# A change to a kernel

A Trainium2 kernel in raw Bass. Each change is traced through the code before it is run; then its result is given, and at the end why.

## The kernel

This version passes the check below. Parts that the changes do not touch are left out, as marked.

~~~python
from contextlib import ExitStack
import numpy as np
import concourse.bass as bass
from concourse import mybir
F32 = mybir.dt.float32
BF16 = mybir.dt.bfloat16
I32 = mybir.dt.int32
AX_X = mybir.AxisListType.X
ALU = mybir.AluOpType
ACT = mybir.ActivationFunctionType
P = 128
H = 128
# ... lines 13 to 15 left out
NT = -(-N // P)
NP = NT * P
N_ET = -(-E // P)
STEPS = N_ET + NT - 1
SC = -(-STEPS // P)
# ... lines 21 to 23 left out
SLOT = 264
# ... lines 25 to 32 left out
REGS = 8
# ... lines 34 to 51 left out
STAGES = {
    "l0": ("turn", "copy", "first", "relu", "second", "residual", *LN1, "affine", *LN2, *NORM2, "table"),
    "l1a": (*NORM0, "scale", "turn", "copy", "first", "bias", *NORM1, "relu", "hturn", *NORM2, "table", "hcopy",
            "second", "residual"),
    "l1b": (*NORM0, "scale", "load", "turn", "copy", "first", "bias", *NORM1, "residual", *LN1, "xturn", "xcopy",
            "parts", "table"),
    "l2": ("present", "turn", "copy", "first", "relu", "second", "residual", *LN1, "xturn", "xcopy", "parts", "table"),
    "l3": ("residual", *LN1, "store"),
}
LAYERS = tuple(STAGES)
PIECES = ("hi", "rest", "mid", "lo")
REGULAR = {
    "l0": ("turn", "copy", "first", "relu", "second", "residual", *LN1, "affine", *LN2, *NORM2, "table", *PIECES),
    "l1a": ("xturn", "xcopy", *NORM0, "scale", "turn", "copy", "first", "bias", *NORM1, "relu", "hturn", *NORM2, "table",
            "hi", "hcopy", "rest", "second", "mid", "residual", "lo"),
    "l1b": STAGES["l1b"],
    "l2": STAGES["l2"],
    "l3": STAGES["l3"],
}
DENSE = ("l0", "l1a", "l1b")
POS = 7
HALF = 4 * POS
REC_STEP, REC = 4, 64
WIN_EDGES = REC - REC_STEP + 1
PAIRS = NP // 4
# ... lines 77 to 86 stand in the diff
    def up(self):
        self.n += 1
        return 1
class Kit:
    pass
def gtiles(g):
    return range(START[g], START[g + 1])
def gslice(g):
    return slice(START[g], START[g + 1])
def wide(ap, c):
    return ap.rearrange("p (t c) -> p t c", c=c)
def spread(bias, n, c):
    return bias[:, 0:c].unsqueeze(1).to_broadcast([P, n, c])
def before_group(g):
    return g - 2 if g == NG - 1 else g - 1
def banks_of(g):
    return {NG - 2: (4, 5), NG - 1: (6, 7)}.get(g, (4, 5, 6, 7))
def low(g):
    return banks_of(g)[:len(banks_of(g)) // 2]
def high(g):
    return banks_of(g)[len(banks_of(g)) // 2:]
def region(buf, g, width, half=0):
    words = GMAX * H2 // (2 if g >= NG - 2 else 1)
    at0 = (words if g == NG - 1 else 0) + half * words // 2
# ... lines 111 to 138 left out
    due, tail, at = {}, [], 0
# ... lines 140 to 163 left out
class Plan:
    def __init__(self, k, layer, regular):
# ... lines 166 to 168 left out
        self.before = LAYERS[:LAYERS.index(layer)]
# ... lines 170 to 175 left out
        self.freed = k.sem("l0_freed") if layer == "l0" else self.summed
    def sem(self, stage):
        return self.k.sem(f"stage_{stage}")
# ... lines 179 to 193 left out
OUTPUTS = {"l0": ("l1a",), "l1a": ("l1b", "h1wr1"), "l1b": ("l2",), "l2": ("l3",)}
DENSE_OUTPUTS = {"l0": (), "l1a": ("h1wr1",), "l1b": ("l2", "nodes")}
# ... lines 196 to 200 left out
def place(s, banks, cols):
    return banks[s // PAIR % len(banks)][:, s % PAIR * H2:s % PAIR * H2 + cols]
def tensor_step(k, p, s, cols, n_banks, newest_ready):
    T = k.nc.tensor
# ... lines 205 to 217 left out
def vector_one_hots(k, p, s, locs):
    V, n = k.nc.vector, min(OH_BATCH, STEPS - s)
    if s + n > OH_RING:
        V.wait_ge(p.product, s + n - OH_RING)
    V.tensor_tensor(k.OH[:, s % OH_RING:s % OH_RING + n, :], k.IOTA.unsqueeze(1).to_broadcast([P, n, P]),
                    locs[:, s:s + n].unsqueeze(2).to_broadcast([P, n, P]), ALU.is_equal).then_inc(p.hot, 1)
def vector_add(k, p, s, cols, n_banks):
    V = k.nc.vector
# ... lines 226 to 231 left out
    dst = k.ACC[:, bass.ds(V.snap(k.ve_regs[s % REGS], min_val=0, max_val=(NT - 1) * SLOT), cols)]
    V.tensor_tensor(dst, dst, place(s, k.bank[:n_banks], cols), ALU.add).then_inc(p.added, 1)
# ... lines 234 to 248 left out
def gather(k, p, i, table, width, at=0):
# ... lines 250 to 252 left out
def turn(k, g, src, width, banks, sem):
    n = 0
    for j in gtiles(g):
        for b in range(width // P):
            t = k.nc.tensor.transpose(k.bank[banks[n // 4]][:, n % 4 * P:(n % 4 + 1) * P],
# ... lines 258 to 260 left out
def copy_out(k, g, dst, width, banks, sem):
    for b, lo in enumerate(range(0, GROUPS[g] * width, 512)):
        m = min(512, GROUPS[g] * width - lo)
        t = k.nc.scalar.copy(region(dst, g, width)[:, lo:lo + m], k.bank[banks[b]][:, 0:m])
    t.then_inc(sem, 1)
def copy_aux(k, g, banks, sem, dst=None):
    dst = k.AUX3[:, gslice(g), :] if dst is None else dst
    for b, q, n in parts(g, 4):
        t = k.nc.scalar.copy(dst[:, q:q + n, :], wide(k.bank[banks[b]][:, 0:n * P], P))
    t.then_inc(sem, 1)
def products(k, g, left, right, width, banks, sem):
    per = 512 // width
    for q in range(GROUPS[g]):
        for i, block in enumerate(left(q)):
            t = k.nc.tensor.matmul(k.bank[banks[q // per]][:, q % per * width:(q % per + 1) * width], block, right[i],
                                   start=i == 0, stop=i == len(right) - 1)
    t.then_inc(sem, 1)
def relu_bias(k, g, bias, sem):
    for b, q, n in parts(g, 4):
        t = k.nc.scalar.activation(region(k.HT, g, P)[:, q * P:(q + n) * P], k.bank[high(g)[b]][:, 0:n * P], ACT.Relu,
# ... lines 281 to 283 left out
    V, at0 = k.nc.vector, GMAX // 2 if g == NG - 1 else 0
# ... lines 285 to 293 left out
def vector_invert(k, p, g, stage):
    V = k.nc.vector
    V.reciprocal(k.RSTD[:, gslice(g)], k.RSTD[:, gslice(g)]).then_inc(k.order.sem, k.order.up())
    V.wait_ge(k.order.sem, k.order.n)
    V.scalar_tensor_tensor(k.NMR[:, gslice(g)], k.MV[:, gslice(g), 0], -1.0, k.RSTD[:, gslice(g)], ALU.mult,
                           ALU.mult).then_inc(p.sem(stage), 1)
def scalar_normalise(k, p, g, src, dst, stage):
    for j in gtiles(g):
        t = k.nc.scalar.activation(dst(j), src(j), ACT.Identity, bias=k.NMR[:, j:j + 1], scale=k.RSTD[:, j:j + 1])
    t.then_inc(p.sem(stage), 1)
def scalar_squares(k, p, g, which, src, width, stage):
    A, n = k.nc.scalar, k.junk
# ... lines 306 to 323 left out
def vector_h_norm(k, conv, g):
    V, o = k.nc.vector, k.order
    V.tensor_tensor(k.HN[:, conv, gslice(g)], k.SS[:, 2, gslice(g)], k.RN[:, 2, gslice(g)],
                    ALU.mult).then_inc(o.sem, o.up())
    V.wait_ge(o.sem, o.n)
    V.tensor_scalar(k.HN[:, conv, gslice(g)], k.HN[:, conv, gslice(g)], k.scal[:, 1 + conv:2 + conv], None,
                    ALU.mult).then_inc(o.sem, o.up())
def vector_scale(k, p, g, rows, conv, stage):
    V, o = k.nc.vector, k.order
    V.tensor_tensor(k.RN[:, 0, gslice(g)], k.RN[:, 0, gslice(g)], k.HN[:, conv, gslice(g)],
                    ALU.mult).then_inc(o.sem, o.up())
    V.wait_ge(o.sem, o.n)
    for j in gtiles(g):
        t = V.tensor_scalar(rows(j), rows(j), k.RN[:, 0, j:j + 1], None, ALU.mult)
    t.then_inc(p.sem(stage), 1)
def vector_normed_rows(k, p, g, src, dst, stage):
    for j in gtiles(g):
        t = k.nc.vector.tensor_scalar(dst(j), src(j), k.RN[:, 2, j:j + 1], None, ALU.mult)
    t.then_inc(p.sem(stage), 1)
def store(k, p, what, g, dst, src):
    if g >= 2:
        k.nc.sync.wait_ge(*p.stored(what, g - 2))
    k.nc.sync.dma_start(dst, src).then_inc(p.stored(what, g)[0], 16)
def tensor_l0(k, p):
    T = k.nc.tensor
    def node(stage, g):
# ... lines 350 to 354 left out
        elif stage == "first":
            T.wait_ge(*p.at("copy", g))
            for b, q, n in parts(g, 4):
                t = T.matmul(k.bank[high(g)[b]][:, 0:n * P], k.w1t0[:], region(k.ZT, g, P)[:, q * P:(q + n) * P],
# ... lines 359 to 372 left out
def vector_l0(k, p):
    V, o = k.nc.vector, k.order
    def node(stage, g):
        if stage == "residual":
            V.wait_ge(*p.at("second", g))
            V.wait_ge(k.sem("l0_aux_set"), NG)
            for b, q, n in parts(g, 4):
                v = k.AUX3[:, START[g] + q:START[g] + q + n, :]
                t = V.tensor_tensor(v, wide(k.bank[low(g)[b]][:, 0:n * H], H), v, ALU.add)
# ... lines 382 to 388 left out
        elif stage == "affine":
            v = k.AUX3[:, gslice(g), :]
            V.wait_ge(*p.at("normalise", g))
            V.tensor_tensor(v, v, spread(k.gam, GROUPS[g], H), ALU.mult).then_inc(o.sem, o.up())
# ... lines 393 to 429 left out
def scalar_l0(k, p):
    A = k.nc.scalar
    def node(stage, g):
        if stage == "copy":
# ... lines 434 to 464 left out
def gpsimd_l0(k, p):
    gpsimd_gathers(k, p, k.tab["l0"], H, 0)
# ... lines 467 to 470 left out
def tensor_l1a(k, p):
    T = k.nc.tensor
    def node(stage, g):
# ... lines 474 to 476 left out
        elif stage == "first":
            T.wait_ge(*p.at("copy", g))
# ... lines 479 to 497 left out
def vector_l1a(k, p):
    V = k.nc.vector
    def node(stage, g):
# ... lines 501 to 509 left out
        elif stage == "bias":
            V.wait_ge(*p.at("first", g))
            for b, q, n in parts(g, 2):
                j = START[g] + q
                t = V.tensor_tensor(k.ACC3[:, j:j + n, 0:H2], wide(k.bank[banks_of(g)[b]][:, 0:n * H2], H2),
# ... lines 515 to 533 left out
        elif stage == "residual":
# ... lines 535 to 537 left out
            for b, q, n in parts(g, 4):
                t = V.tensor_tensor(wide(region(k.HT, g, H)[:, q * H:(q + n) * H], H),
                                    wide(k.bank[low(g)[b]][:, 0:n * H], H), spread(k.bl1, n, H), ALU.add)
# ... lines 541 to 549 left out
def scalar_l1a(k, p):
    A = k.nc.scalar
    def node(stage, g):
# ... lines 553 to 560 left out
        elif stage == "copy":
# ... lines 562 to 593 left out
def sync_l1a(k, p):
    S = k.nc.sync
    for stage, g in [p.due[s] for s in sorted(p.due)] + p.tail:
# ... lines 597 to 599 left out
        elif stage == "residual":
            S.wait_ge(*p.at("residual", g))
            store(k, p, "h1wr1", g, table_rows(k.aux1, g), wide(region(k.HT, g, H), H))
def tensor_l1b(k, p):
    T = k.nc.tensor
    def node(stage, g):
# ... lines 606 to 608 left out
        elif stage == "first":
            T.wait_ge(*p.at("copy", g))
            products(k, g, lambda q: blocks(k.ZT, g, q, 2), [k.wl1[:, 0, :], k.wl1[:, 1, :]], H, low(g), p.sem(stage))
        elif stage == "xturn":
            T.wait_ge(*p.at("normalise", g))
            turn(k, g, k.xt, H, high(g), p.sem(stage))
# ... lines 615 to 624 left out
def vector_l1b(k, p):
    V = k.nc.vector
    def node(stage, g):
# ... lines 628 to 636 left out
        elif stage == "bias":
            V.wait_ge(*p.at("first", g))
            V.wait_ge(k.sem(f"load_h1wr1_{g % 2}"), 16 * (g // 2 + 1))
            for b, q, n in parts(g, 4):
                rows = k.rows3(g)[:, q:q + n, :]
                t = V.tensor_tensor(rows, wide(k.bank[low(g)[b]][:, 0:n * H], H), rows, ALU.add)
# ... lines 643 to 649 left out
        elif stage == "residual":
            V.wait_ge(*p.at("inverse1", g))
            for j in gtiles(g):
                t = V.scalar_tensor_tensor(k.row3(j), k.row3(j), k.RN[:, 1, j:j + 1], k.xt(j), ALU.mult, ALU.add)
# ... lines 654 to 660 left out
        elif stage == "table":
# ... lines 662 to 664 left out
            for b, q, n in parts(g, 2):
                j = START[g] + q
                both = wide(k.bank[banks_of(g)[b]][:, 0:n * H2], H2)
# ... lines 668 to 678 left out
def scalar_l1b(k, p):
    A = k.nc.scalar
    def node(stage, g):
# ... lines 682 to 689 left out
        elif stage == "copy":
# ... lines 691 to 704 left out
        elif stage == "xcopy":
            A.wait_ge(*p.at("xturn", g))
            copy_aux(k, g, high(g), p.sem(stage))
# ... lines 708 to 725 left out
def tensor_l2(k, p):
    T = k.nc.tensor
    def node(stage, g):
# ... lines 729 to 731 left out
        elif stage == "first":
            T.wait_ge(*p.at("copy", g))
            for b, q, n in parts(g, 4):
                o = k.bank[high(g)[b]][:, 0:n * P]
# ... lines 736 to 741 left out
        elif stage == "xturn":
            T.wait_ge(*p.at("normalise", g))
            turn(k, g, k.xt, H, high(g), p.sem(stage))
# ... lines 745 to 781 left out
def vector_l2(k, p):
    V, o = k.nc.vector, k.order
    def node(stage, g):
        if stage == "present":
# ... lines 786 to 788 left out
            for j in gtiles(g):
                t = V.tensor_scalar(k.ACC3[:, j, 0:H], k.ACC3[:, j, 0:H], k.ACC3[:, j, H:H + 1], None, ALU.mult)
            t.then_inc(p.sem(stage), 1)
        elif stage == "residual":
            V.wait_ge(*p.at("second", g))
            for b, q, n in parts(g, 4):
                V.tensor_tensor(k.ACC3[:, START[g] + q:START[g] + q + n, 0:H], wide(k.bank[low(g)[b]][:, 0:n * H], H),
# ... lines 796 to 805 left out
        elif stage == "table":
# ... lines 807 to 809 left out
            rows = wide(region(k.HT, g, H2), H2)
            for b, q, n in parts(g, 2):
                t = V.tensor_tensor(rows[:, q:q + n, :], wide(k.bank[banks_of(g)[b]][:, 0:n * H2], H2),
# ... lines 813 to 819 left out
    def message(i):
        if i < N_ET:
            V.wait_ge(*p.landed(i))
            rows = k.RG3[:, i % RING, UP:UP + H]
            V.scalar_tensor_tensor(rows, k.ww[:], k.WEIGHT[:, i:i + 1], rows, ALU.mult,
# ... lines 825 to 854 left out
def scalar_l2(k, p):
    A = k.nc.scalar
    def node(stage, g):
        if stage == "copy":
# ... lines 859 to 871 left out
        elif stage == "xcopy":
            A.wait_ge(*p.at("xturn", g))
            copy_aux(k, g, high(g), p.sem(stage))
# ... lines 875 to 879 left out
    for c in range(NCH):
# ... lines 881 to 887 left out
        A.copy(k.RG3[:, slot:slot + n, 0:H], wide(k.bank[BACK][:, 0:n * P], P)).then_inc(k.sem("l2_back_copied"), 1)
# ... lines 889 to 900 left out
def sync_l2(k, p):
# ... lines 902 to 906 left out
    def table(g):
        S.wait_ge(*p.at("table", g))
        store(k, p, "l3", g, table_rows(k.tab["l3"], g, 2), wide(region(k.HT, g, H2), H2))
    def load_mask(c):
        if c >= 2:
            S.wait_ge(k.sem("l2_scanned"), c - 1)
        S.dma_start(k.MASK[:, c % 2, :], k.mask_dram[0:1, c * 512:(c + 1) * 512].to_broadcast([P, 512])).then_inc(
# ... lines 914 to 929 left out
    T = k.nc.tensor
# ... lines 931 to 936 left out
def vector_l3(k, p):
    V = k.nc.vector
# ... lines 939 to 951 left out
    for g in range(NG):
        V.wait_ge(k.sem("l3_self"), g + 1)
        for b, q, n in parts(g, 4):
            j = START[g] + q
            t = V.tensor_tensor(k.ACC3[:, j:j + n, 0:H], wide(k.bank[k.pairs[g % 2][b]][:, 0:n * H], H),
# ... lines 957 to 968 left out
    A = k.nc.scalar
# ... lines 970 to 994 left out
LAYER_PROGRAMS = {
    "l0": (tensor_l0, vector_l0, scalar_l0, gpsimd_l0, sync_l0),
# ... lines 997 to 1001 left out
WINDOW_CHUNKS = ((0, 16), (16, SETS))
PIECE_CHUNKS = [(t, min(t + 4, NT)) for t in range(0, NT, 4)]
def tensor_windows(k):
    T = k.nc.tensor
    for c in range(SC):
        T.wait_ge(k.sem("win_compared"), c + 1)
        for s in range(SETS):
# ... lines 1009 to 1011 left out
    for cc in range(0, SETS // 2, 4):
        last = min(cc + 4, SETS // 2)
        T.wait_ge(k.sem("win_keyed"), 1 if 2 * last <= WINDOW_CHUNKS[0][1] else 2)
        if cc:
            T.wait_ge(k.sem("win_copied"), cc // 4)
        for pairs in range(cc, last):
            at = slice((pairs - cc) * P, (pairs - cc + 1) * P)
            T.matmul(k.bank[6][:, at], k.KW[:, 2 * pairs:2 * pairs + 2, :].rearrange("p h e -> p (h e)"), k.IDB,
                     start=True, stop=True)
            t = T.matmul(k.bank[7][:, at], k.SW[:, 2 * pairs:2 * pairs + 2, :].rearrange("p h e -> p (h e)"), k.IDB,
                         start=True, stop=True)
        t.then_inc(k.sem("win_turned"), 1)
def vector_windows(k):
    V, o = k.nc.vector, k.order
    def settled():
        V.wait_ge(o.sem, o.n)
    V.tensor_copy(k.FIRSTW[:], k.DROWS[:, :, 0]).then_inc(o.sem, o.up())
    V.tensor_copy(k.IDB, k.IDENT)
    V.memset(k.ones_b[:], 1.0)
    V.wait_ge(k.load_windows.sem, k.load_windows.n)
    settled()
    for c in range(SC):
# ... lines 1034 to 1040 stand in the diff
    V.tensor_scalar(k.WTK[:], k.WTK[:], -1.0, 0.0, ALU.add, ALU.max).then_inc(o.sem, o.up())
    settled()
    V.tensor_copy(k.WTKI[:], k.WTK[:]).then_inc(k.sem("win_boundary"), 1)
    for n, (a, b) in enumerate(WINDOW_CHUNKS):
        less = k.LTW[:, 0:(b - a) * P].rearrange("p (s e) -> p s e", e=P)
        V.wait_ge(k.sem(f"win_rows_{n}"), 16 * (b - a))
        V.tensor_tensor(less, k.BRW[:, a:b, :], k.THR[:, a:b].unsqueeze(2).to_broadcast([P, b - a, P]),
                        ALU.is_lt).then_inc(o.sem, o.up())
        settled()
        V.tensor_reduce(k.WCNT[:, a:b], less, AX_X, ALU.add).then_inc(o.sem, o.up())
        settled()
        V.scalar_tensor_tensor(k.WCNT[:, a:b], k.WTK[:, a:b], float(P), k.WCNT[:, a:b], ALU.mult,
                               ALU.add).then_inc(o.sem, o.up())
        settled()
        V.tensor_copy(k.WSTI[:, a:b], k.WCNT[:, a:b]).then_inc(o.sem, o.up())
        settled()
        V.tensor_scalar(k.WSTI[:, a:b], k.WSTI[:, a:b], 2, None, ALU.logical_shift_right).then_inc(k.sem("win_starts"), 1)
# ... lines 1058 to 1071 stand in the diff
                               ALU.add).then_inc(k.sem("win_keyed"), 1)
        if n + 1 < len(WINDOW_CHUNKS):
            V.wait_ge(k.sem("win_keyed"), n + 1)
def scalar_windows(k):
    A = k.nc.scalar
    def middle(i):
        a, b = PIECE_CHUNKS[i]
        A.wait_ge(k.sem("x_rest"), i + 1)
        A.copy(k.XP0[:, a:b, 1, :], k.R1[i % 4][:, 0:b - a, :]).then_inc(k.sem("x_mid"), 1)
    for i, (a, b) in enumerate(PIECE_CHUNKS):
        A.copy(k.XP0[:, a:b, 0, :], k.X[:, a:b, :]).then_inc(k.sem("x_hi"), 1)
        if i:
# ... lines 1084 to 1090 stand in the diff
def gpsimd_windows(k):
    G = k.nc.gpsimd
    def rest(i):
        a, b = PIECE_CHUNKS[i]
        G.wait_ge(k.sem("x_hi"), i + 1)
        if i >= 4:
            G.wait_ge(k.sem("x_lo"), i - 3)
        G.tensor_tensor(k.R1[i % 4][:, 0:b - a, :], k.X[:, a:b, :], k.XP0[:, a:b, 0, :],
                        ALU.subtract).then_inc(k.sem("x_rest"), 1)
    def lowest(i):
        a, b = PIECE_CHUNKS[i]
        G.wait_ge(k.sem("x_mid"), i + 1)
        G.tensor_tensor(k.XP0[:, a:b, 2, :], k.R1[i % 4][:, 0:b - a, :], k.XP0[:, a:b, 1, :],
                        ALU.subtract).then_inc(k.sem("x_lo"), 1)
    def gathers(name, dst, table, index, a, b):
        for s in range(a, b):
            G.indirect_dma_start(dst[:, s, :], None, table,
                                 bass.IndirectOffsetOnAxis(ap=index[:, s:s + 1], axis=0)).then_inc(k.sem(name), 16)
    half = len(PIECE_CHUNKS) // 2
    for i in range(half):
# ... lines 1111 to 1119 left out
    for i in range(half, len(PIECE_CHUNKS)):
# ... lines 1121 to 1123 left out
HALVES = {"l0": 1, "l1a": 1, "l1b": 2}
N_SUMS = {"l0": 2, "l1a": 4, "l1b": 2}
# ... lines 1126 to 1128 left out
def slab(k, layer, j):
    return k.slabs[layer][j % len(k.slabs[layer])]
# ... lines 1131 to 1140 left out
def tensor_sums(k, p, j, q, moving):
    T, n = k.nc.tensor, N_SUMS[p.layer]
    if q == 0 and p.layer == "l0":
        T.wait_ge(k.sem("l0_slab"), j + 1)
    if q in (0, HALF // POS) and p.layer != "l0":
# ... lines 1146 to 1148 left out
    for s in range(POS * q, POS * q + POS):
        for m, b in enumerate(sums_banks(p, j)):
            t = T.matmul(k.bank[b][:, 0:3 * H].rearrange("p (k c) -> p k c", c=H), slab(k, p.layer, j)[:, s, :],
                         moving(s, m), start=s == 0, stop=s == NT - 1)
    if q in (HALF // POS - 1, POS - 1):
        t.then_inc(p.product, 1)
def sums_of(k, p, j):
    b = sums_banks(p, j)
    return k.PS[:, b[0]:b[-1] + 1, 0:3 * H].rearrange("p b (k c) -> p b c k", c=H)
def load_slab(k, layer, j, h):
    if j < NT:
        a, b = ((0, HALF), (HALF, NT))[h]
        k.nc.sync.dma_start(slab(k, layer, j)[:, a:b, :].rearrange("p s d -> p (s d)"),
                            k.counts_dram[j][:, a * P:b * P]).then_inc(slab_landed(k, layer, j, h)[0], 16)
def row_pieces_hi(k, p, g, dst, src, stage):
    k.nc.scalar.copy(dst, src).then_inc(p.sem(stage), 1)
def row_pieces_rest(k, p, g, dst, src, piece, stage):
    k.nc.vector.tensor_tensor(dst, src, piece, ALU.subtract).then_inc(p.sem(stage), 1)
def tensor_counts(k, j, u):
    T, unit, half = k.nc.tensor, UNITS * j + u, 2 * j + u // 4
    T.wait_ge(k.sem("l0_onehot"), half + 1)
# ... lines 1170 to 1181 stand in the diff
    def node(stage, g):
        if stage == "turn":
            T.wait_ge(p.summed, START[g + 1])
            if before_group(g) >= 0:
                T.wait_ge(*p.at("residual", before_group(g)))
            turn(k, g, gbuf_row(k, 0, H), H, low(g), p.sem(stage))
        elif stage == "first":
            T.wait_ge(*p.at("copy", g))
            for b, q, n in parts(g, 4):
                t = T.matmul(k.bank[high(g)[b]][:, 0:n * P], k.w1t0[:], region(k.ZT, g, P)[:, q * P:(q + n) * P],
                             start=True, stop=True)
            t.then_inc(p.sem(stage), 1)
        elif stage == "second":
            T.wait_ge(*p.at("relu", g))
            products(k, g, lambda q: blocks(k.HT, g, q), [k.w2t0[:]], H, low(g), p.sem(stage))
    tensor_windows(k)
    T.wait_ge(k.load_weights.sem, k.load_weights.n)
    for u in range(UNITS):
        tensor_counts(k, 0, u)
    T.wait_ge(k.sem("x_lo"), len(PIECE_CHUNKS))
    for n in range(POS * NT):
        j, q = divmod(n, POS)
        if j + 1 < NT:
            for u in UNITS_AT[q]:
                tensor_counts(k, j + 1, u)
        tensor_sums(k, p, j, q, lambda s, m: k.XP0[:, s, :, :])
        for stage, g in p.due.get(n, ()):
            node(stage, g)
    for stage, g in p.tail:
        node(stage, g)
def dense_vector_l0(k, p):
    V, o = k.nc.vector, k.order
# ... lines 1214 to 1225 stand in the diff
        g, row = group_of(j), gbuf_row(k, 0, H)(j)
        V.wait_ge(p.product, 2 * j + 2)
        if j == START[g] and g >= 2:
            V.wait_ge(*p.at("lo", g - 2))
        V.tensor_reduce(row, sums_of(k, p, j)[:, 0], AX_X, ALU.add).then_inc(p.freed, 1)
        V.wait_ge(p.freed, j + 1)
        V.scalar_tensor_tensor(row, k.X[:, j, :], k.scal[:, 0:1], row, ALU.mult, ALU.add).then_inc(p.summed, 1)
    def node(stage, g):
        aux = gbuf(k, g, H, H2)
        if stage == "sum":
            sum_up(START[g])
        elif stage == "residual":
            V.wait_ge(*p.at("second", g))
            for b, q, n in parts(g, 4):
                t = V.tensor_tensor(aux[:, q:q + n, :], wide(k.bank[low(g)[b]][:, 0:n * H], H),
                                    spread(k.b2_0, n, H), ALU.add)
# ... lines 1242 to 1250 left out
        elif stage == "affine":
            V.wait_ge(*p.at("normalise", g))
            V.tensor_tensor(aux, aux, spread(k.gam, GROUPS[g], H), ALU.mult).then_inc(o.sem, o.up())
# ... lines 1254 to 1265 left out
            vector_floor(k, p, g, 2, stage)
        elif stage == "inverse2":
            V.wait_ge(*p.at("root2", g))
            vector_inverse(k, p, g, 2, stage)
        elif stage == "table":
            V.wait_ge(*p.at("inverse2", g))
            vector_h_norm(k, 0, g)
            vector_normed_rows(k, p, g, k.xt, gbuf_row(k, 0, H), stage)
        elif stage == "rest":
            V.wait_ge(*p.at("hi", g))
            row_pieces_rest(k, p, g, aux, gbuf(k, g, 0, H), k.XB[:, gslice(g), 0, :], stage)
        elif stage == "lo":
            V.wait_ge(*p.at("mid", g))
            row_pieces_rest(k, p, g, k.XB[:, gslice(g), 2, :], aux, k.XB[:, gslice(g), 1, :], stage)
    V.wait_ge(k.load_weights.sem, k.load_weights.n)
    V.wait_ge(k.load_x.sem, k.load_x.n)
# ... lines 1282 to 1288 stand in the diff
        j, q = divmod(n, POS)
# ... lines 1290 to 1298 stand in the diff
        node(stage, g)
def dense_scalar_l0(k, p):
    A = k.nc.scalar
    def counts(j, u):
        unit, banks = UNITS * j + u, k.count_banks[(UNITS * j + u) % 2]
        A.wait_ge(k.sem("l0_counted"), unit + 1)
# ... lines 1305 to 1313 stand in the diff
            A.wait_ge(*p.at("turn", g))
            copy_out(k, g, k.ZT, H, low(g), p.sem(stage))
        elif stage == "relu":
            A.wait_ge(*p.at("first", g))
            relu_bias(k, g, k.b1_0, p.sem(stage))
        elif stage == "deviation":
            A.wait_ge(*p.at("stats", g))
            scalar_deviation(k, p, g, stage)
        elif stage == "normalise":
            A.wait_ge(*p.at("invert", g))
            scalar_normalise(k, p, g, gbuf_row(k, H, H2), gbuf_row(k, H, H2), stage)
        elif stage == "deviation2":
            A.wait_ge(*p.at("stats2", g))
            scalar_deviation(k, p, g, stage)
        elif stage == "normalise2":
            A.wait_ge(*p.at("invert2", g))
# ... lines 1330 to 1355 left out
def dense_gpsimd_l0(k, p):
# ... lines 1357 to 1359 left out
    for j in range(NT):
        own = slab(k, "l0", j)[:, j, :]
        G.wait_ge(k.sem("l0_slab_units"), UNITS * (j + 1))
        G.tensor_tensor(own, own, k.IDB, ALU.add).then_inc(k.sem("l0_slab"), 1)
def dense_sync_l0(k, p):
    S = k.nc.sync
    for dst, src in ((k.loc_dram[0], k.LOC), (k.loc_dram[1], k.LOCEND), (k.bases_dram, k.BASES)):
        S.dma_start(dst, src).then_inc(k.sem("park"), 16)
    for j in range(NT):
        S.wait_ge(k.sem("l0_slab"), j + 1)
        S.dma_start(k.counts_dram[j], slab(k, "l0", j).rearrange("p s d -> p (s d)")).then_inc(slab_stored(k, j)[0], 16)
    S.wait_ge(k.sem("l0_counted"), UNITS * NT)
# ... lines 1372 to 1375 left out
def dense_tensor_l1a(k, p):
    T = k.nc.tensor
    def node(stage, g):
        if stage == "xturn":
            if before_group(g) >= 0:
                T.wait_ge(*p.at("xcopy", before_group(g)))
            turn(k, g, k.xt, H, high(g), p.sem(stage))
# ... lines 1383 to 1387 left out
        elif stage == "first":
            T.wait_ge(*p.at("copy", g))
# ... lines 1390 to 1406 left out
def dense_vector_l1a(k, p):
    V = k.nc.vector
# ... lines 1409 to 1414 left out
    def node(stage, g):
# ... lines 1416 to 1427 left out
        elif stage == "bias":
            V.wait_ge(*p.at("first", g))
            for b, q, n in parts(g, 2):
                t = V.tensor_tensor(gbuf(k, g, 0, H2)[:, q:q + n, :], wide(k.bank[banks_of(g)[b]][:, 0:n * H2], H2),
# ... lines 1432 to 1453 left out
        elif stage == "residual":
# ... lines 1455 to 1457 left out
            for b, q, n in parts(g, 4):
                t = V.tensor_tensor(wide(region(k.HT, g, H)[:, q * H:(q + n) * H], H),
                                    wide(k.bank[low(g)[b]][:, 0:n * H], H), spread(k.bl1, n, H), ALU.add)
# ... lines 1461 to 1472 left out
def dense_scalar_l1a(k, p):
    A = k.nc.scalar
    def node(stage, g):
        if stage == "xcopy":
            A.wait_ge(*p.at("xturn", g))
            A.wait_ge(p.summed, START[g] + 1)
            copy_aux(k, g, high(g), p.sem(stage), gbuf(k, g, H, H2))
# ... lines 1480 to 1485 left out
        elif stage == "copy":
# ... lines 1487 to 1523 left out
def dense_sync_l1a(k, p):
    S, ahead = k.nc.sync, len(k.slabs["l1a"])
    def node(stage, g):
        if stage == "residual":
            S.wait_ge(*p.at("residual", g))
            store(k, p, "h1wr1", g, table_rows(k.aux1, g), wide(region(k.HT, g, H), H))
# ... lines 1530 to 1546 left out
    for dst, src in ((k.LOC, k.loc_dram[0]), (k.LOCEND, k.loc_dram[1]), (k.BASES, k.bases_dram)):
        S.dma_start(dst, src).then_inc(k.sem("park"), 16)
    for stage, g in p.tail:
        node(stage, g)
def dense_tensor_l1b(k, p):
    T = k.nc.tensor
    def node(stage, g):
# ... lines 1554 to 1558 left out
        elif stage == "first":
            T.wait_ge(*p.at("copy", g))
            products(k, g, lambda q: blocks(k.ZT, g, q, 2), [k.wl1[:, 0, :], k.wl1[:, 1, :]], H, low(g), p.sem(stage))
        elif stage == "xturn":
            T.wait_ge(*p.at("normalise", g))
            turn(k, g, k.xt, H, high(g), p.sem(stage))
# ... lines 1565 to 1576 left out
def dense_vector_l1b(k, p):
    V = k.nc.vector
    def sum_up(j):
        g = group_of(j)
        V.wait_ge(p.product, 2 * j + 2)
        if j == START[g] and g >= 2:
            V.wait_ge(*p.stored("nodes", g - 2))
# ... lines 1584 to 1586 left out
    def node(stage, g):
# ... lines 1588 to 1598 left out
        elif stage == "bias":
            V.wait_ge(*p.at("first", g))
            V.wait_ge(k.sem(f"load_h1wr1_{g % 2}"), 16 * (g // 2 + 1))
            for b, q, n in parts(g, 4):
                rows = k.rows3(g)[:, q:q + n, :]
                t = V.tensor_tensor(rows, wide(k.bank[low(g)[b]][:, 0:n * H], H), rows, ALU.add)
# ... lines 1605 to 1611 left out
        elif stage == "residual":
            V.wait_ge(*p.at("inverse1", g))
            for j in gtiles(g):
                t = V.scalar_tensor_tensor(k.row3(j), k.row3(j), k.RN[:, 1, j:j + 1], k.xt(j), ALU.mult, ALU.add)
# ... lines 1616 to 1622 left out
        elif stage == "table":
# ... lines 1624 to 1626 left out
            for b, q, n in parts(g, 2):
                both = wide(k.bank[banks_of(g)[b]][:, 0:n * H2], H2)
# ... lines 1629 to 1639 left out
def dense_scalar_l1b(k, p):
    A = k.nc.scalar
    def node(stage, g):
# ... lines 1643 to 1648 left out
        elif stage == "copy":
# ... lines 1650 to 1663 left out
        elif stage == "xcopy":
            A.wait_ge(*p.at("xturn", g))
            copy_aux(k, g, high(g), p.sem(stage), gbuf(k, g, H, H2))
# ... lines 1667 to 1673 left out
def dense_sync_l1b(k, p):
# ... lines 1675 to 1680 left out
    def table(g):
        S.wait_ge(*p.at("table", g))
        store(k, p, "l2", g, table_rows(k.tab["l2"], g), k.out3(g))
        store(k, p, "nodes", g, k.nodes_dram[:, gslice(g), :], gbuf(k, g, 0, H2))
    def load_nodes(g):
        S.wait_ge(*p.stored("nodes", g))
# ... lines 1687 to 1716 left out
DENSE_PROGRAMS = {
    "l0": (dense_tensor_l0, dense_vector_l0, dense_scalar_l0, dense_gpsimd_l0, dense_sync_l0),
# ... lines 1719 to 1732 left out
def prep_tensor(k, a):
    T = k.nc.tensor
# ... lines 1735 to 1740 left out
    for b, v in ((1, k.BK), (2, k.FL), (3, k.CE)):
        t = T.matmul(k.bank[b][:, 0:2 * P], v.to_broadcast([P, P]), k.SHIFT2, start=True, stop=True)
# ... lines 1743 to 1755 left out
def prep_vector(k, a):
    V, o, col, TK, BK = k.nc.vector, k.prep_order, k.col, k.TK, k.BK
# ... lines 1758 to 1763 left out
    V.tensor_scalar(k.KROW, k.IOTA, 1.0, float(P), ALU.add, ALU.mult).then_inc(o.sem, o.up())
# ... lines 1765 to 1775 left out
    V.tensor_scalar(col(2600, P), k.BROWF, k.BOUND, None, ALU.is_lt, ALU.add, accum_out=k.CNT).then_inc(o.sem, o.up())
    settled()
    V.scalar_tensor_tensor(BK, TK, float(P), k.CNT, ALU.mult, ALU.add).then_inc(o.sem, o.up())
# ... lines 1779 to 1784 left out
    V.tensor_scalar(BP, BK, float(P - 1), None, ALU.add).then_inc(o.sem, o.up())
# ... lines 1786 to 1801 left out
    V.tensor_tensor(NSTEP, ROWC[:, 0:NT], ROWF[:, P:P + NT], ALU.subtract)
    V.memset(ONEROW, 1.0)
    V.tensor_tensor(DIFF, ROWF[:, 0:NT], ROWF[:, P:P + NT], ALU.subtract).then_inc(o.sem, o.up())
    settled()
    V.tensor_tensor(NSTEP, NSTEP, NOTEMPTY, ALU.mult).then_inc(o.sem, o.up())
    settled()
    V.tensor_tensor_scan(TEND, ONEROW, NSTEP, 0.0, ALU.mult, ALU.add)
    V.tensor_tensor(DIFF, DIFF, NSTEP, ALU.subtract).then_inc(o.sem, o.up())
    settled()
    JS, IS, JC, SUB, ISUM = col(4200, SC), col(4210, SC), col(4220, SC), col(4230, SC), col(4240, SC)
    for c in range(SC):
# ... lines 1813 to 1816 left out
        V.tensor_tensor_reduce(out=col(4800 + 64 * c, NT), in0=GE, in1=DIFF, scale=1.0, scalar=0.0, op0=ALU.mult,
# ... lines 1818 to 1822 left out
    V.tensor_scalar(ISF, IS, float(N_ET - 1), None, ALU.min)
    V.tensor_scalar(JC, JS, float(NT - 1), float(SLOT), ALU.min, ALU.mult)
    V.tensor_scalar(SUB, JS, float(P), None, ALU.mult).then_inc(o.sem, o.up())
# ... lines 1826 to 1829 left out
    V.tensor_tensor(k.APART, k.AHEAD, k.ZT[:, 0:ROWS].bitcast(I32), ALU.subtract).then_inc(o.sem, o.up())
# ... lines 1831 to 1846 left out
    V.tensor_scalar(k.SLF[:, 0:SC], SLI, float(SLOT), None, ALU.mult)
# ... lines 1848 to 1851 left out
    V.scalar_tensor_tensor(k.SRC3, k.SRC[:], 2.0, k.TYPE, ALU.mult, ALU.add).then_inc(k.sem("prep_src3"), 1)
    V.tensor_tensor(k.NEQ, k.ZT[:, 0:ROWS].bitcast(I32), k.DPREV, ALU.not_equal).then_inc(o.sem, o.up())
    settled()
    V.tensor_scalar(k.NEQ, k.NEQ, -2.0, 1.0, ALU.mult, ALU.add).then_inc(o.sem, o.up())
    settled()
    V.tensor_scalar(k.MASKV, k.NEQ, BIG, None, ALU.mult).then_inc(k.sem("prep_mask"), 1)
    V.wait_ge(k.sem("gather_step_rows"), 16 * 2 * SC)
    for c in range(SC):
        t = V.tensor_scalar(k.LC[:, c * P:(c + 1) * P], k.DCUR[:, c * P:(c + 1) * P], SUB[:, c:c + 1], None, ALU.subtract)
# ... lines 1861 to 1863 left out
    V.scalar_tensor_tensor(k.LE, k.LC, 1.0, NE, ALU.add, ALU.mult).then_inc(o.sem, o.up())
    settled()
    V.tensor_scalar(k.LE, k.LE, -1.0, None, ALU.add).then_inc(k.sem("prep_places"), 1)
    for n, dst in enumerate((k.LOC, k.LOCEND)):
        for h in range(2):
            c0, c1 = (0, 4) if h == 0 else (4, SC)
            V.wait_ge(k.sem("prep_places_turned"), 2 * n + h + 1)
            V.tensor_copy(dst[:, c0 * P:c1 * P], k.bank[2 * n + h][:, 0:(c1 - c0) * P]).then_inc(k.sem("prep_tables"), 1)
def prep_sync(k, a):
    S = k.nc.sync
    def load(count, dst, src):
        S.dma_start(dst, src).then_inc(count.sem, 16)
        count.n += 16
    def row(w, *srcs):
        at = 0
        for s in srcs:
            n = s.shape[-1]
            load(k.load_weights, w[:, at:at + n], s.to_broadcast([P, n]))
            at += n
    load(k.load_src, k.SRC[:], a["src_cols"])
    load(k.load_dst, k.CST[:], a["consts"])
# ... lines 1885 to 1890 left out
    load(k.load_windows, k.THR16, a["thresholds"].to_broadcast([P, SETS * P]))
# ... lines 1892 to 1924 left out
SRC_A, SRC_B, SLAB = NT * 384, 4 * NT * 64, NT * 64
# ... lines 1926 to 1930 left out
    e.wait_ge(k.store_src3.sem, 32)
def build(nc, a, out):
    ctx = ExitStack()
    with ctx:
        k = Kit()
        k.nc, k.out = nc, out
        named, scope = {}, [ctx]
        def sem(name):
            if name not in named:
                named[name] = scope[-1].enter_context(nc.semaphore(name))
            return named[name]
        def sb(name, shape, dt=F32):
            return ctx.enter_context(nc.sbuf_tensor(name, shape, dt))
        def dram(name, shape, dt=F32):
            return nc.dram_tensor(name, shape, dt, kind="Internal").ap()
        k.sem = sem
# ... lines 1947 to 1953 stand in the diff
        k.WEIGHT = sb("edge_weights", [P, N_ET])
        k.FLAG = sb("irregular", [1, 1], I32)
        k.one_eps = sb("one_plus_eps", [P, 1])
        k.ST = sb("bn_parts", [P, GMAX, 6])
        k.MV = sb("mean_var", [P, NT, 2])
        k.RSTD = sb("rstd", [P, NT])
        k.NMR = sb("neg_mean_rstd", [P, NT])
        k.SS = sb("sumsq", [P, 3, NT])
        k.NRM = sb("norms", [P, 3, NT])
# ... lines 1963 to 1968 stand in the diff
        at = lambda a, n: k.ARENA[:, a:a + n]
        k.ACC, k.RG = at(0, NT * SLOT), at(NT * SLOT, RING * SLOT)
        k.OH = at(NT * SLOT + RING * SLOT, OH_RING * P).rearrange("p (s e) -> p s e", e=P)
        park = at(PARK, 2 * ROWS + ROWS + 512)
        k.LOC, k.LOCEND = park[:, 0:ROWS], park[:, ROWS:2 * ROWS]
        k.BASES = park[0:2, 2 * ROWS:3 * ROWS].bitcast(I32)
        k.MASK = park[:, 3 * ROWS:].bitcast(BF16).rearrange("p (n e) -> p n e", e=512)
        sa = at(0, SRC_A)
        sb_ = at(SRC_A, SRC_B)
        slab_at = lambda v, a: v[:, a:a + SLAB].bitcast(BF16).rearrange("p (s d) -> p s d", d=P)
        k.XP0 = sa[:, 0:NT * 192].bitcast(BF16).rearrange("p (t k c) -> p t k c", k=3, c=H)
        k.XB = sb_[:, 0:NT * 192].bitcast(BF16).rearrange("p (t k c) -> p t k c", k=3, c=H)
        k.XP1 = sa.bitcast(BF16).rearrange("p (t k c) -> p t k c", k=3, c=H2)
        k.H1 = wide(sa, 384)[:, :, 0:H2]
        k.GB = at(SRC_A + SRC_B, 2 * 4 * H2).rearrange("p (n t c) -> p n t c", n=2, c=H2)
        k.R1 = [at(SRC_A + SRC_B + n * 512, 512).rearrange("p (t c) -> p t c", c=H) for n in range(4)]
        k.slabs = {"l0": [slab_at(sa, NT * 192 + n * SLAB) for n in range(2)],
# ... lines 1986 to 1998 stand in the diff
        k.BRW = sb_[:, 4 * SETS * 64:6 * SETS * 64].bitcast(I32).rearrange("p (s e) -> p s e", e=P)
        k.LTW = sb_[:, 0:SETS * 64].bitcast(BF16)
# ... lines 2001 to 2006 stand in the diff
            BF16).rearrange("p (s e) -> p s e", e=REC) for n in range(2))
        k.IDENT, k.SHIFT2, k.IOTA = k.CST[:, 0:P], k.CST[:, 0:2 * P], k.CST[:, 2 * P:3 * P]
        k.STEPNO, k.BOUND = k.CST[:, 3 * P:3 * P + SC], k.CST[:, 3 * P + SC:3 * P + SC + 1]
# ... lines 2010 to 2016 stand in the diff
        k.bank = [k.PS[:, b, :] for b in range(8)]
        k.pairs = ((4, 5), (6, 7))
        k.xt = lambda j: k.X[:, j, :]
        k.aux = lambda j: k.AUX3[:, j, :]
        k.acc = lambda w: lambda j: k.ACC3[:, j, 0:w]
        k.rows3 = lambda g: wide(region(k.HT, g, H), H)
        k.out3 = lambda g: wide(region(k.HT, g, H, 1), H)
        k.row3 = lambda j: k.rows3(group_of(j))[:, j - START[group_of(j)], :]
        k.SCAN = [k.JUNK[:, 2 * n:2 * n + 2, :].rearrange("p a b -> p (a b)") for n in range(2)]
        k.w1t0, k.w2t0, k.b1_0 = sb("l0_w1t", [P, H]), sb("l0_w2t", [P, H]), sb("l0_b1", [P, 1])
        k.b2_0, k.gam, k.bet = sb("l0_b2", [P, H]), sb("l0_gamma", [P, H]), sb("l0_beta", [P, H])
        k.scal = sb("scalars", [P, 3])
        k.wl0, k.wr0, k.bl0, k.bl1 = sb("l1_wl0", [P, H2]), sb("l1_wr0", [P, H2]), sb("l1_bl0", [P, H2]), sb("l1_bl1", [P, H])
        k.wl1, k.wr1 = sb("l1_wl1", [P, 2, H]), sb("l1_wr1", [P, 2, H])
        k.wms, k.ww, k.bm = sb("l2_wm", [P, 2, H]), sb("l2_ww", [P, H]), sb("l2_bm", [P, H])
        k.w1_2, k.b1_2, k.w2_2, k.b2_2 = sb("l2_w1", [P, 2, H]), sb("l2_b1", [P, 1]), sb("l2_w2", [P, H]), sb("l2_b2", [P, H])
        k.wdc, k.bdc, k.wst, k.bs = sb("l3_wdc", [P, 2, H]), sb("l3_bdc", [P, H2]), sb("l3_wst", [P, H]), sb("l3_bs", [P, H])
        k.tab = {"l0": a["x"], "l1a": dram("tab_l1a", [NP, H]), "l1b": dram("tab_l1b", [NP, H2]),
# ... lines 2035 to 2087 left out
            common = set(named)
            with ExitStack() as own:
                scope.append(own)
                program(regular)
                scope.pop()
            for name in set(named) - common:
                del named[name]
        with nc.If(irregular == 0):
            branch(True)
        with nc.Else():
            branch(False)
def kernel(**k):
    import concourse.bacc as bacc
    from concourse.bass_utils import run_bass_kernel_spmd as run
    def padded(v, n, fill):
        v = np.asarray(v)
        return np.concatenate([v, np.full((n - v.shape[0],) + v.shape[1:], fill, v.dtype)])
# ... lines 2105 to 2111 stand in the diff
    consts[:, 3 * P:3 * P + SC] = np.arange(SC)[None, :] * P + np.arange(P)[:, None]
    consts[:, 3 * P + SC] = P * (np.arange(P) + 1)
    never = float(2 * ROWS)
    consts[:, 3 * P + SC + 1:3 * P + 2 * SC + 1] = np.array(NEWEST + [never] * (ROWS - STEPS)).reshape(SC, P).T
# ... lines 2116 to 2122 stand in the diff
        "x": padded(k["x"], NP, 0), "src_cols": tiles(src), "type_cols": tiles(k["edge_type_2"]),
        "dst_rows": edge_rows(dst), "next_rows": edge_rows(dst[1:]),
        "prev_rows": edge_rows(np.concatenate([np.full(1, NO_NODE, dst.dtype), dst])),
        "ahead_rows": padded(dst[WIN_EDGES:], ROWS * P, 2 * NO_NODE).reshape(ROWS, P),
        "records": np.concatenate([rows_of(dst, NO_NODE), rows_of(src, 0)], axis=1).astype(np.int32),
        "thresholds": window.T.reshape(1, -1).astype(np.int16),
        "weight_cols": tiles(k["edge_weight"]), "consts": consts,
        "l0_w1t": k["L0_gnn_W1"].T, "l0_w2t": k["L0_gnn_W2"].T, "l0_b1": r("L0_gnn_b1"), "l0_b2": r("L0_gnn_b2"),
        "l0_gamma": r("L0_gnn_gamma"), "l0_beta": r("L0_gnn_beta"), "l0_eps": r("L0_gnn_eps"),
        "l1_scale0": r("L1_gnn_scale0"), "l1_scale1": r("L1_gnn_scale1"),
        "l1_wl0": k["L1_gnn_Wl0"], "l1_wr0": k["L1_gnn_Wr0"], "l1_wl1": k["L1_gnn_Wl1"], "l1_wr1": k["L1_gnn_Wr1"],
        "l1_bl0": r("L1_gnn_bl0"), "l1_bl1": r("L1_gnn_bl1"),
        "l2_wm": k["L2_gnn_Wm"], "l2_bm": r("L2_gnn_bm"), "l2_w1": k["L2_gnn_W1"], "l2_b1": r("L2_gnn_b1"),
        "l2_w2": k["L2_gnn_W2"], "l2_b2": r("L2_gnn_b2"),
        "l3_wdt": k["L3_gnn_W_data"].T, "l3_wct": k["L3_gnn_W_control"].T, "l3_wst": k["L3_gnn_W_self"].T,
        "l3_bd": r("L3_gnn_b_data"), "l3_bc": r("L3_gnn_b_control"), "l3_bs": r("L3_gnn_b_self"),
    }
    arrays = {n: np.ascontiguousarray(v) for n, v in arrays.items()}
# ... lines 2141 to 2145 left out
~~~

## The check

Each version is built for the chip and then run in the instruction-level simulator with its race detector on. The run must end, and the outputs must be finite and agree with the reference within bounds. A version can fail by a data race, a semaphore race, a deadlock, NaN or inf, wrong values, a read of memory that it has not written, or a refusal by the build. The simulator fills memory that was never written with NaN and refuses most reads of bytes that still belong to an earlier tile.

## Change 1, to the kernel above

~~~diff
--- before.py
+++ after.py
@@ -77,10 +77,10 @@
 SETS = 2 * -(-PAIRS // P)
 TILE_PAIRS = P // 4
 HALF_PAIRS = TILE_PAIRS // 2
-KEYS = 2 * NT
+KEYS = 4 * NT
 UNITS = 8
 UNITS_AT = ((0, 1), (2,), (3,), (4, 5), (6,), (7,), ())
-ONEHOT_RING = 3
+KEY_RING, OHS_RING = 2, 3
 class Count:
     def __init__(self, sem):
         self.sem, self.n = sem, 0
@@ -1034,7 +1034,9 @@
         if c >= 3:
             V.wait_ge(k.sem("win_counted"), c - 2)
         V.tensor_scalar(k.CMPW[c % 3], k.THR16, k.FIRSTW[:, c:c + 1], None, ALU.is_gt).then_inc(k.sem("win_compared"), 1)
-    V.tensor_copy(k.IOTA16, k.IOTA.unsqueeze(2).to_broadcast([P, P, HALF_PAIRS]))
+    V.tensor_copy(k.IOTA16[:, 0:P, :], k.IOTA.unsqueeze(2).to_broadcast([P, P, HALF_PAIRS]))
+    V.tensor_scalar(k.IOTA16[:, P:KEYS, :], k.IOTA[:, 0:KEYS - P].unsqueeze(2).to_broadcast([P, KEYS - P, HALF_PAIRS]),
+                    float(P), None, ALU.add)
     V.wait_ge(k.sem("win_counted"), SC)
     V.tensor_reduce(k.WTK[:], wide(k.bank[5][:, 0:SETS * SC], SC), AX_X, ALU.add).then_inc(o.sem, o.up())
     settled()
@@ -1058,14 +1060,15 @@
     for n, (a, b) in enumerate(WINDOW_CHUNKS):
         m = (b - a) * REC
         dst, src = k.RECW[:, a:b, 0:REC], k.RECW[:, a:b, REC:2 * REC]
-        rel, far, key, high, low7 = (x[:, 0:m] for x in (k.WREL, k.WFAR, k.WKEY, k.WHIGH, k.WLOW))
+        rel, rel4, far, key, high, low7 = (x[:, 0:m] for x in (k.WREL, k.WREL4, k.WFAR, k.WKEY, k.WHIGH, k.WLOW))
         V.wait_ge(k.sem(f"win_records_{n}"), 16 * (b - a))
         V.tensor_tensor(wide(rel, REC), dst, k.THR[:, a:b].unsqueeze(2).to_broadcast([P, b - a, REC]), ALU.subtract)
+        V.tensor_tensor(wide(rel4, REC), dst, k.THR4[:, a:b].unsqueeze(2).to_broadcast([P, b - a, REC]), ALU.subtract)
         V.tensor_scalar(wide(high, REC), src, 7, None, ALU.logical_shift_right)
         V.tensor_scalar(wide(low7, REC), src, P - 1, None, ALU.bitwise_and).then_inc(o.sem, o.up())
         settled()
         V.scalar_tensor_tensor(far, rel, -1.0, rel, ALU.add, ALU.mult)
-        V.scalar_tensor_tensor(key, high, 2.0, rel, ALU.mult, ALU.add).then_inc(o.sem, o.up())
+        V.scalar_tensor_tensor(key, high, 4.0, rel4, ALU.mult, ALU.add).then_inc(o.sem, o.up())
         V.tensor_copy(k.SW[:, a:b, :], wide(low7, REC))
         settled()
         V.scalar_tensor_tensor(k.KW[:, a:b, :], wide(far, REC), 1024.0, wide(key, REC), ALU.mult,
@@ -1084,7 +1087,7 @@
             middle(i - 1)
     middle(len(PIECE_CHUNKS) - 1)
     for cc in range(0, SETS // 2, 4):
-        n = (min(cc + 4, SETS // 2) - cc) * P
+        n = min((cc + 4) * P, PAIRS) - cc * P
         A.wait_ge(k.sem("win_turned"), cc // 4 + 1)
         A.copy(k.KT[:, cc * P:cc * P + n], k.bank[6][:, 0:n])
         A.copy(k.ST16[:, cc * P:cc * P + n], k.bank[7][:, 0:n]).then_inc(k.sem("win_copied"), 1)
@@ -1170,12 +1173,10 @@
     if unit >= 2:
         T.wait_ge(k.sem("l0_slab_units"), unit - 1)
     for i in range(4):
-        c = (4 * u + i) % HALF_PAIRS
-        for h in range(2):
-            at, bank = slice(REC * h, REC * h + REC), k.bank[k.count_banks[unit % 2][h]]
-            t = T.matmul(bank[:, 0:8 * NT].rearrange("p (s d) -> p s d", d=8)[:, :, 2 * i:2 * i + 2],
-                         k.OHS[half % ONEHOT_RING][at, :, c],
-                         k.KEY[half % ONEHOT_RING][at, :, c].rearrange("p (s r) -> p s r", r=2), start=True, stop=True)
+        c, bank = (4 * u + i) % HALF_PAIRS, k.bank[k.count_banks[unit % 2][i // 2]]
+        t = T.matmul(bank[:, 0:8 * NT].rearrange("p (s d) -> p s d", d=8)[:, :, 4 * (i % 2):4 * (i % 2) + 4],
+                     k.OHS[half % OHS_RING][:, :, c],
+                     k.KEY[half % KEY_RING][:, :, c].rearrange("p (s d) -> p s d", d=4), start=True, stop=True)
     t.then_inc(k.sem("l0_counted"), 1)
 def dense_tensor_l0(k, p):
     T = k.nc.tensor
@@ -1214,12 +1215,12 @@
     def one_hots(half):
         if half >= 2 * NT:
             return
-        if half >= ONEHOT_RING:
-            V.wait_ge(k.sem("l0_counted"), 4 * (half - ONEHOT_RING + 1))
+        if half >= KEY_RING:
+            V.wait_ge(k.sem("l0_counted"), 4 * (half - KEY_RING + 1))
         at = slice(half * HALF_PAIRS, (half + 1) * HALF_PAIRS)
-        V.tensor_tensor(k.KEY[half % ONEHOT_RING], k.IOTA16[:, 0:KEYS, :],
+        V.tensor_tensor(k.KEY[half % KEY_RING], k.IOTA16[:, 0:KEYS, :],
                         k.KT[:, at].unsqueeze(1).to_broadcast([P, KEYS, HALF_PAIRS]), ALU.is_equal)
-        V.tensor_tensor(k.OHS[half % ONEHOT_RING], k.IOTA16,
+        V.tensor_tensor(k.OHS[half % OHS_RING], k.IOTA16[:, 0:P, :],
                         k.ST16[:, at].unsqueeze(1).to_broadcast([P, P, HALF_PAIRS]),
                         ALU.is_equal).then_inc(k.sem("l0_onehot"), 1)
     def sum_up(j):
@@ -1282,7 +1283,7 @@
     vector_windows(k)
     V.wait_ge(k.sem("win_copied"), -(-SETS // 8))
     V.wait_ge(k.sem("park"), 16 * 3)
-    for half in range(ONEHOT_RING):
+    for half in range(4):
         one_hots(half)
     V.wait_ge(k.sem("x_lo"), len(PIECE_CHUNKS))
     for n in range(POS * NT):
@@ -1290,9 +1291,10 @@
         if q == 0:
             if 0 < j <= START[NG - 2]:
                 sum_up(j - 1)
-            one_hots(2 * j + 3)
         elif q == 3:
             one_hots(2 * j + 4)
+        elif q == 6:
+            one_hots(2 * j + 5)
         for stage, g in p.due.get(n, ()):
             node(stage, g)
     for stage, g in p.tail:
@@ -1305,9 +1307,9 @@
         if u == 0 and j >= 2:
             A.wait_ge(p.product, 2 * (j - 1))
             A.wait_ge(*slab_stored(k, j - 2))
-        nodes = slab(k, "l0", j)[:, :, 16 * u:16 * u + 16].rearrange("p s (i h r) -> p s i h r", h=2, r=2)
-        for h in range(2):
-            t = A.copy(nodes[:, :, :, h, :], k.bank[banks[h]][:, 0:8 * NT].rearrange("p (s i r) -> p s i r", i=4, r=2))
+        for b in range(2):
+            t = A.copy(slab(k, "l0", j)[:, :, 16 * u + 8 * b:16 * u + 8 * b + 8],
+                       k.bank[banks[b]][:, 0:8 * NT].rearrange("p (s d) -> p s d", d=8))
         t.then_inc(k.sem("l0_slab_units"), 1)
     def node(stage, g):
         if stage == "copy":
@@ -1947,7 +1949,7 @@
         k.X = sb("x_nodes", [P, NT, H])
         k.ARENA = sb("arena", [P, ARENA])
         k.SRC = sb("src_cols", [P, N_ET], I32)
-        k.CST = sb("consts", [P, 3 * P + 3 * SC + 1 + NT + SETS])
+        k.CST = sb("consts", [P, 3 * P + 3 * SC + 1 + NT + 2 * SETS])
         k.ZT = sb("zt", [P, GMAX * H2])
         k.HT = sb("ht", [P, GMAX * H2])
         k.JUNK = sb("junk", [P, 4, H2])
@@ -1963,6 +1965,7 @@
         k.RN = sb("rnorms", [P, 3, NT])
         k.HN = sb("h_norm", [P, 2, NT])
         k.ones, k.eps_col = sb("ones", [P, 1]), sb("ln_eps", [P, 1])
+        k.IDB = sb("identity_bf16", [P, P], BF16)[:, :]
         k.ones_b, k.FIRSTW = sb("ones_bf16", [P, 1], BF16), sb("row_firsts", [P, SC])
         k.WTK, k.WTKI = sb("win_row", [P, SETS]), sb("win_row_index", [P, SETS], I32)
         k.WCNT, k.WSTI = sb("win_start", [P, SETS]), sb("win_record_index", [P, SETS], I32)
@@ -1986,13 +1989,12 @@
                    "l1a": [slab_at(sb_, NT * 192), slab_at(park, 0)],
                    "l1b": [slab_at(sb_, n * SLAB) for n in range(4)]}
         tables = sa[:, NT * 192 + 2 * SLAB:]
-        k.KT, k.ST16 = (tables[:, n * SETS * 32:(n + 1) * SETS * 32].bitcast(BF16) for n in range(2))
-        k.IOTA16 = tables[:, SETS * 64:SETS * 64 + P * 8].bitcast(BF16).rearrange("p (v c) -> p v c", c=HALF_PAIRS)
-        k.IDB = tables[:, SETS * 64 + P * 8:SETS * 64 + P * 8 + 64].bitcast(BF16)
+        k.KT, k.ST16 = (tables[:, n * PAIRS // 2:(n + 1) * PAIRS // 2].bitcast(BF16) for n in range(2))
+        k.IOTA16 = tables[:, PAIRS:PAIRS + KEYS * 8].bitcast(BF16).rearrange("p (v c) -> p v c", c=HALF_PAIRS)
         k.KEY = [park[:, n * KEYS * 8:(n + 1) * KEYS * 8].bitcast(BF16).rearrange("p (v c) -> p v c", c=HALF_PAIRS)
-                 for n in range(ONEHOT_RING)]
+                 for n in range(KEY_RING)]
         k.OHS = [sb_[:, NT * 192 + n * P * 8:NT * 192 + (n + 1) * P * 8].bitcast(BF16).rearrange(
-            "p (v c) -> p v c", c=HALF_PAIRS) for n in range(ONEHOT_RING)]
+            "p (v c) -> p v c", c=HALF_PAIRS) for n in range(OHS_RING)]
         k.count_banks = ((2, 3), (5, 7))
         k.THR16 = sb_[:, 0:SETS * 64].bitcast(mybir.dt.int16)
         k.CMPW = [sb_[:, (n + 1) * SETS * 64:(n + 2) * SETS * 64].bitcast(BF16) for n in range(3)]
@@ -2001,6 +2003,7 @@
         k.WLOW = sb_[:, 0:1024].bitcast(I32)
         scratch = sb_[:, SETS * 64:]
         k.WREL, k.WFAR, k.WKEY, k.WHIGH = (scratch[:, n * 1024:(n + 1) * 1024] for n in range(4))
+        k.WREL4 = sb_[:, 6 * SETS * 64:6 * SETS * 64 + 1024]
         k.WHIGH = k.WHIGH.bitcast(I32)
         k.RECW = sa[:, NT * 192:NT * 192 + SETS * P].bitcast(I32).rearrange("p (s e) -> p s e", e=P)
         k.KW, k.SW = (sa[:, NT * 192 + SETS * P + n * SETS * 32:NT * 192 + SETS * P + (n + 1) * SETS * 32].bitcast(
@@ -2010,7 +2013,8 @@
         k.AT_MOST = k.CST[:, 3 * P + SC + 1:3 * P + 2 * SC + 1]
         k.AT_LEAST = k.CST[:, 3 * P + 2 * SC + 1:3 * P + 3 * SC + 1]
         k.END_BY = k.CST[:, 3 * P + 3 * SC + 1:3 * P + 3 * SC + 1 + NT]
-        k.THR = k.CST[:, 3 * P + 3 * SC + 1 + NT:]
+        k.THR = k.CST[:, 3 * P + 3 * SC + 1 + NT:3 * P + 3 * SC + 1 + NT + SETS]
+        k.THR4 = k.CST[:, 3 * P + 3 * SC + 1 + NT + SETS:]
         k.ACC3, k.RG3 = wide(k.ACC[:, :], SLOT), wide(k.RG[:, :], SLOT)
         k.AUX3 = k.ACC3[:, :, UP:UP + H]
         k.PS = ctx.enter_context(nc.psum_tensor("banks", [P, 8, 512], F32))
@@ -2105,7 +2109,7 @@
     src, dst = np.asarray(k["src"]), np.asarray(k["dst"])
     tiles = lambda v: padded(v, N_ET * P, 0).reshape(N_ET, P).T
     edge_rows = lambda v: padded(v, ROWS * P, NO_NODE).reshape(ROWS, P)
-    consts = np.zeros((P, 3 * P + 3 * SC + 1 + NT + SETS), np.float32)
+    consts = np.zeros((P, 3 * P + 3 * SC + 1 + NT + 2 * SETS), np.float32)
     consts[:, 0:P] = np.eye(P)
     consts[:, P:2 * P] = np.eye(P, k=1)
     consts[:, 2 * P:3 * P] = np.arange(P)
@@ -2116,7 +2120,8 @@
     consts[:, 3 * P + 2 * SC + 1:3 * P + 3 * SC + 1] = np.array(OLDEST + [-1] * (ROWS - STEPS)).reshape(SC, P).T
     consts[:, 3 * P + 3 * SC + 1:3 * P + 3 * SC + 1 + NT] = [DONE_BY[START.index(t + 1) - 1] if t + 1 in START else never for t in range(NT)]
     window = 2 * (np.arange(SETS)[None, :] % 2 + 2 * np.arange(P)[:, None] + 2 * P * (np.arange(SETS)[None, :] // 2))
-    consts[:, 3 * P + 3 * SC + 1 + NT:] = window
+    consts[:, 3 * P + 3 * SC + 1 + NT:3 * P + 3 * SC + 1 + NT + SETS] = window
+    consts[:, 3 * P + 3 * SC + 1 + NT + SETS:] = window - window % 4
     rows_of = lambda v, fill: np.lib.stride_tricks.sliding_window_view(padded(v, E + 2 * REC, fill), REC)[:E + REC:REC_STEP]
     r = lambda name: np.asarray(k[name]).reshape(1, -1)
     arrays = {
~~~

### Trace

1. The hunks, in order.
- Constants: `KEYS` 2*NT to 4*NT; `ONEHOT_RING` 3 becomes `KEY_RING, OHS_RING = 2, 3`.
- `vector_windows`: `IOTA16` is filled by two ops, and `rel4`/`WREL4` is added. `key` becomes 4*high+rel4.
- `scalar_windows`: the copy width is cut at `PAIRS`.
- `tensor_counts`: one matmul of 128 rows and 4 keys per column, bank `i // 2`.
- `one_hots`: two rings, waits based on `KEY_RING`. Prologue of 4 halves, then calls at q==3 and q==6.
- Scalar `counts`: contiguous runs of 8 nodes per bank.
- `build`: `CST` wider by SETS, `IDB` its own tensor, `KT`, `ST16`, `IOTA16` and `KEY` laid out anew, `OHS` only with `OHS_RING` for `ONEHOT_RING`, `WREL4`, `THR4`.
- Host: `consts` wider, with a second threshold block.

2. Sizes. `tensor_sums` runs s over POS*q..POS*q+6 for q 0..6 and stops at `s == NT - 1`, so NT = 49. Hence PAIRS = 32*49 = 1568, SETS = 26, KEYS = 196, SLAB = 3136, SRC_A = 18816 and SRC_B = 12544 words. `UNITS*NT` = 392 units, 98 halves.

3. Does the layout of `tables` hold? It starts at 9408+6272 = 15680 and ends at 18816: 3136 words. KT takes 0..784, ST16 784..1568, IOTA16 1568..1568+196*8 = 3136. The fit is exact. RECW spans 9408..12736 and KW/SW 12736..14400, both below 15680. `IDB`, formerly behind IOTA16, now has its own bytes and is written by `V.tensor_copy(k.IDB, k.IDENT)` before `win_keyed`, on which `tensor_windows` waits.

4. `KEY` in `park`: 2*1568 = 3136 words, against 2352 before. The park area also yields `slab_at(park, 0)`, whose rearrange needs the same 3136 words, so the range exists. It may reach into BASES, but `V.wait_ge(k.sem("park"), 16 * 3)` covers all three saves before the first one-hot. On the far side, `S.wait_ge(k.sem("l0_counted"), UNITS * NT)` stands in `dense_sync_l0` ahead of any l1a load there.

5. `WREL4`: sb_ 9984..11008. BRW ends at 6*26*64 = 9984, CMPW at 6656, scratch at 1664+4096 = 5760. OHS spans 9408..12480 and overlaps it, but OHS is written by the same Vector queue after both chunks' reads, which lie behind `settled()` and `win_copied`. Chunk 0 uses 1024 words, chunk 1 10*64 = 640. Chunk 1's rewrite follows `V.wait_ge(k.sem("win_keyed"), n + 1)`. Is the write visible to the key op? Vector's queue is strict FIFO, two later ops follow, and `low7` carries the increment that `settled()` awaits. That covers `rel4` as it covers `rel`.

6. Key values. window = 2*(s%2)+4p+512*(s//2); window%4 = 2*(s%2), so THR4 is the base of four nodes. A record inside its window has rel 0 or 1, rel4 0..1 for even sets and 2..3 for odd. Key = 4*high+rel4, at most 4*48+3 = 195, exact in bf16. Outside, rel*(rel-1) is at least 2, so KW is at least 2048-1 and rounds near 2048, never into 0..195. Each edge therefore still matches once, in the half of the column that owns its pair. The `consts` width and the `CST` width agree, and `THR` now ends before `THR4`.

7. IOTA16. The first op writes 0..127, the second IOTA[0:68]+128 = 128..195, exact in bf16. It is a Vector `tensor_scalar` on SBUF with a fp32 immediate, which is legal. Both are unsignalled, but the later WTK reduce increments and is waited on many times before `one_hots`.

8. Scalar copy width: cc = 0, 4, 8 give 512; cc = 12 gives min(2048,1568)-1536 = 32, ending KT at 1568. Four increments meet `-(-SETS // 8)` = 4. The last half, 97, reads 1552..1568, all written.

9. Matmul. Column 4u+i holds nodes 16u+4i+d. Bank i//2, offset 4*(i%2)+d, maps to node 16u+8b+offset, which is exactly the slice copied by `counts`. The four matmuls fill all 392 columns of both banks. Two start=True groups share a bank, each complete in one instruction on disjoint columns; as the Trainium skill's PSUM page says, `first_mm` clears bits and not data, so the earlier half stays. K is 128 and no row tiles remain, so no row-tile collision arises. N = 196, and the bank holds 392 of 512 words. Bank reuse: unit waits `l0_slab_units` >= unit-1, so unit-2 has been drained; Scalar waits `l0_counted` >= unit+1.

10. Ring reuse. `one_hots(h)` waits `l0_counted` >= 4*(h-1): every unit of half h-2 is done. KEY slot h%2 is free, and OHS slot h%3, last used by h-3, is free too.

11. Does the tighter wait deadlock? Prologue: half 2 needs 4 units, half 3 needs 8. Tensor issues `tensor_counts(k, 0, u)` for u 0..7 before its `x_lo` wait, needing onehot 1 for u 0..3, 2 for u 4..7, and slab units up to 6 from Scalar. Those come from Scalar's own stream; the lines placing its `counts` calls are left out, though Tensor could not pass this point previously without the same copies. GpSimd's x pieces wait on Scalar and itself, not on this Vector position.

12. Middle trip, j = 10. Vector q=3 builds half 24, waiting 92 units, i.e. through tile 11 unit 3, issued by Tensor at (10,2). At q=6 half 25 waits 96, through tile 11 unit 7, issued at (10,5). Tensor needs half 24 at (11,0) and half 25 at (11,3). Each wait reaches to the previous slot, and Tensor's counts precede that slot's nodes. For Tensor to be stuck there it would need a Vector stage from a later slot. Its bank release for tile 10 depends on at most `sum_up(8)`, run by Vector at (9,0). Unit 91 needs slab unit 89 (u=1 of tile 11); Scalar there waits `p.product` >= 20 and the store of tile 9, both upstream.

13. First trips: Tensor at (0,0) needs half 2 and at (0,3) half 3, both from the prologue; Vector builds half 4 at (0,3), half 5 at (0,6). Last: (46,3) builds 96 waiting 380, issued at (46,2); (46,6) builds 97 waiting 384. At j = 47, 98 and 99 return early. The sequence is 0..97 without gap or repeat, so `l0_onehot` ends at 98.

14. Added SBUF is 104+256 bytes; the total cannot be formed. GpSimd's `own + IDB` works on bf16 in SBUF, unchanged.

15. Weighing: no fault was found. The riskiest new access is the rewrite of a two-slot `KEY` ring, closed by `V.wait_ge(k.sem("l0_counted"), 4 * (half - KEY_RING + 1))`, whose slot distance steps 11 to 13 found acyclic. The residual risk is Scalar's unseen placing of counts. The forecast is that the version passes.

Verdict before the run: it passes the check (chance of passing: 88 in 100).

### Result

The version passed the check. It also gave the right result on a Trainium2 chip.

## Why change 1 passed

A near version deadlocked:

~~~text
DeadlockException: Deadlock detected!
simulate(): machine quiescent with 41 timeline(s) still parked — deadlock:
  core 0 I-5656: parked on SemWait { wait: SyncWait { sync_type: semaphore, id: 155, ant_name: Some("l0_counted"), wait_mode: sem_ge_imm, wait_value: Some(12), wait_reg: None }, receive_overhead_ns: 7 }
  core 0 I-609: parked on SemWait { wait: SyncWait { sync_type: semaphore, id: 148, ant_name: Some("l0_onehot"), wait_mode: sem_ge_imm, wait_value: Some(3), wait_reg: None }, receive_overhead_ns: 12 }
[cut]
~~~

From that version to this one:

~~~diff
--- before.py
+++ after.py
@@ -1284,5 +1284,5 @@
     V.wait_ge(k.sem("win_copied"), -(-SETS // 8))
     V.wait_ge(k.sem("park"), 16 * 3)
-    for half in range(KEY_RING):
+    for half in range(4):
         one_hots(half)
     V.wait_ge(k.sem("x_lo"), len(PIECE_CHUNKS))
~~~

The easiest place to break is the hand-over from the one-hot prologue to the steady loop. The loop builds `one_hots(2 * j + 4)` at q == 3 and `one_hots(2 * j + 5)` at q == 6, so its first halves are 4 and 5. Nothing but the prologue can build 0 to 3, and `for half in range(4):` does so.

Its last two calls reuse the two `KEY` slots. They wait for `l0_counted` 4 and 8, which Tensor supplies through `tensor_counts(k, 0, u)` without needing half 2 or 3.

The near version wrote `range(KEY_RING)`, that is 2, so halves 2 and 3 were never built. Tensor finished 8 units. It then took unit 8, which is half 2, and stopped at `T.wait_ge(k.sem("l0_onehot"), half + 1)`, the printed wait for 3. Vector went on to half 4 and waited for 4 * (4 - 2 + 1) = 12 on `l0_counted`, the other printed wait. The count stood at 8 and `l0_onehot` at 2, so neither could move.

Before the change, the prologue built 0 to 2 and `one_hots(2 * j + 3)` at j = 0 built 3, so no half was missing. The deciding rule comes from the code: prologue and loop must together build each half once, in order, each before Tensor needs it. The message confirms the deadlock when two are missing.

The trace in hindsight. The forecast was right. Step 13 decided it: it takes halves 2 and 3 from the prologue, starts the loop at 4 and 5, and finds 0..97 without gap. Step 11 gives the prologue waits, 4 and 8. Steps 11 and 12 rested on left-out lines: where Scalar calls `counts`, and Tensor's wait in `tensor_sums` before it reuses a bank, on which the `sum_up(8)` bound depends. The pass settles, for the simulator run, the doubt over Scalar's placing of counts and the untotalled SBUF space; the chip run separately gave the right result.

To carry over. When a change alters a ring's depth and the look-ahead of its producer loop, list the indices built by the prologue and by the first loop trips. Check that they join without a gap, apart from whether each slot's reuse wait is right.
